# A change to a kernel

A Trainium2 kernel in raw Bass. Each change is traced through the code before it is run; then its result is given, and at the end why.

## The inputs

From the reference program:

~~~python
kernel_name = 'mk_hybrid_d1_jaxref_r4_5c9068'
~~~

The reference program's inputs, by name, type and shape:

~~~text
L0_attn_a_x: float32 [4, 1024, 256]
L0_attn_a_ln_gamma: float32 [256]
L0_attn_a_ln_beta: float32 [256]
L0_attn_a_w_qkv: float32 [256, 768]
L0_attn_a_b_qkv: float32 [768]
L0_attn_a_w_out: float32 [256, 256]
L0_attn_a_b_out: float32 [256]
L0_attn_b_Wk: float32 [64, 256]
L0_attn_b_Wv: float32 [64, 256]
L0_attn_b_Wq: float32 [64, 256]
L0_attn_b_Wo: float32 [256, 64]
L0_attn_b_ckw: float32 [64, 4]
L0_attn_b_ckb: float32 [64]
L0_attn_b_cvw: float32 [64, 4]
L0_attn_b_cvb: float32 [64]
L0_attn_b_cqw: float32 [64, 4]
L0_attn_b_cqb: float32 [64]
L0_attn_b_mW1: float32 [64, 64]
L0_attn_b_mW2: float32 [64, 64]
L0_attn_b_aW: float32 [64, 256]
L0_attn_b_ab: float32 [64]
L0_attn_b_eW: float32 [64, 256]
L0_attn_b_eb: float32 [64]
L0_attn_b_tW: float32 [64, 256]
L0_attn_b_tb: float32 [64]
L0_attn_b_norm_g: float32 [256]
L0_attn_b_gW: float32 [256, 256]
L0_attn_b_gb: float32 [256]
L0_ffn_weight: float32 [256, 256]
~~~

## The kernel

This version passes the check below. Parts that the changes do not touch are left out, as marked.

~~~python
from contextlib import ExitStack
import numpy as np
import concourse.bass as bass
from concourse import mybir
ALU = mybir.AluOpType
ACT = mybir.ActivationFunctionType
AX = mybir.AxisListType
F32 = mybir.dt.float32
F32R = mybir.dt.float32r
P = 128
B, T, C = 4, 1024, 256
TOK = B * T
H, HD = 16, 16
# ... lines 14 to 20 left out
class Steps:
    def __init__(self, eng, sem):
        self.eng, self.sem, self.base, self.k = eng, sem, 0, 0
    def at(self, base):
        self.base, self.k = base, 0
    def did(self, ins):
        self.k += 1
        ins.then_inc(self.sem, 1)
    def settle(self):
        self.eng.wait_ge(self.sem, self.base + self.k)
# ... lines 31 to 38 left out
def moments(dve, steps, src, stats, mv, ready, passed):
    n = src.shape[1]
    for i in range(n):
        steps.did(dve.bn_stats(stats[:, i, :], src[:, i, :]))
# ... lines 43 to 52 left out
SCALARS = (-0.5, LN_EPS, RMS_EPS, 1.0, 0.0)
S_MINUS_HALF, S_LN_EPS, S_RMS_EPS, S_ONE, S_ZERO = range(5)
def scalar(const, which, shape):
    col = const["scalars"][:, which:which + 1]
    for _ in shape[2:]:
        col = col.unsqueeze(len(col.shape))
    return col.to_broadcast(shape)
def inverse_deviation(pool, steps, var, const, tmp, rstd, ready):
    steps.did(pool.tensor_tensor(tmp, var, scalar(const, S_LN_EPS, tmp.shape), ALU.add))
    steps.settle()
    pool.tensor_tensor(rstd, tmp, scalar(const, S_MINUS_HALF, rstd.shape), ALU.pow).then_inc(ready, 1)
GH = 4
NG = B * H // GH
CG = GH * HD
QC = T // CHUNK
KT = T // P
PARTS = 2
PAIRS = 3
Q_PART = (0, 0, 1)
K_PART = (0, 1, 0)
HP = GH // 2
DATA_ROWS = PAIRS * HD
ROWS = P // 2
MROW = ROWS - 2
BASES = (0, P // 2)
STACK_LOADS = 16 * 2 * 2 * PAIRS
def r32(ap):
    return ap.bitcast(F32R)
SLOTS = 3
P_RING = 3
S_RING = 3
M_PAIRS = 2
M_MMS = GH * (CHUNK // P) * (T // CHUNK)
AHEAD = M_MMS // 2
def load_stacks(sp, qk_parts, stacks, g, slot):
    for qk, stack, part in ((0, stacks["q"], Q_PART), (1, stacks["k"], K_PART)):
        src = qk_parts[qk, bass.ds(g * CG, CG)].rearrange("(hp par d) a t -> par d a hp t", par=2, d=HD)
        for par, base in enumerate(BASES):
            for i in range(PAIRS):
                sp.dma_start(stack[slot][base + i * HD:base + (i + 1) * HD], src[par][:, part[i]]).then_inc(stacks["loaded"][slot], 16)
def project(nc, cols, rows, const, w, qk_parts, stacks, v_all, x_all):
    with ExitStack() as ctx:
        def sb(name, shape, dt=F32):
            return ctx.enter_context(nc.sbuf_tensor("p1_" + name, shape, dt))
        sems = []
        ctx.callback(retire, nc, sems)
        def sem(name):
            sems.append(nc.alloc_semaphore("p1_" + name))
            return sems[-1]
        wq = sb("wq", [P, CH, 3 * C])
        h, hT = sb("h", [P, 2, TPC, C]), sb("hT", [P, 2, CH, CHUNK])
        parts = sb("parts", [P, 2, 4, PARTS, CHUNK])
        stats, mv = sb("stats", [P, NCH, TPC, 6]), sb("mv", [P, NCH, TPC, 2])
        ln_mul, ln_add = sb("ln_mul", [P, 2]), sb("ln_add", [P, 2])
        tmp, rstd = sb("var_eps", [P, NCH, 2, TPC]), sb("rstd", [P, NCH, 2, TPC])
        shift, gain = sb("shift", [P, NCH, TPC]), sb("gain", [P, NCH, TPC])
        wt, size, small, ones = sb("wt", [P, CH, C]), sb("size", [P, CH, C]), sb("small", [P, 8]), sb("ones", [P, P])
        ps_t = ctx.enter_context(nc.psum_tensor("ps_t", [P, CH, CHUNK], F32))
        ps_qk = ctx.enter_context(nc.psum_tensor("ps_qk", [P, 4, CHUNK], F32))
        ps_v = ctx.enter_context(nc.psum_tensor("ps_v", [P, 2, 2, C], F32))
        x_in = [sem(f"x{n}_loaded") for n in range(NCH)]
        wq_in, wt_in, vec_in, rows_in, later_in = map(sem, ("w_qkv_loaded", "w_ffn_loaded", "columns_loaded", "rows_loaded", "later_weights"))
        consts, pool_own, ones_placed = map(sem, ("pool_constants", "pool_steps", "ones_placed"))
        row_sums, total, scale_taken, ternary_steps = map(sem, ("row_sums", "total", "scale_taken", "ternary_steps"))
        own, passed, var_ready, rstd_ready, sums_ready = map(sem, ("vector_steps", "passed", "variance", "rstd", "gain_and_shift"))
        h_ready, hT_turned, hT_ready, x_taken = map(sem, ("h", "hT_in_psum", "hT", "x_plus_y"))
        qk_ready, hi_ready, lo_ready, v_ready, v_taken = map(sem, ("qk_in_psum", "hi", "lo", "v_in_psum", "v_taken"))
        parts_out = [[sem(f"parts_{j}_stored_{k}") for j in range(4)] for k in ("even", "odd")]
        x_c = w["x"].rearrange("(n i p) c -> n p i c", i=TPC, p=P)
        tiles = lambda n: slice(TPC * n, TPC * n + TPC)
        block = ctx.enter_context(nc.Block())
        @block.sync
        def _(sp):
            for n in range(NCH):
                sp.dma_start(x_all[:, tiles(n)], x_c[n]).then_inc(x_in[n], 16)
            for name in ("w_out", "w_p", "w_gate"):
                sp.dma_start(const[name][:], w[name].rearrange("(g p) n -> p g n", p=P)).then_inc(later_in, 16)
            sp.dma_start(const["w_o"][LO], w["w_o"]).then_inc(later_in, 16)
            sp.wait_ge(consts, 11)
            for stack in stacks["k"]:
# ... lines 133 to 138 stand in the diff
                    for stored in parts_out[0] + parts_out[1]:
                        sp.wait_ge(stored, 16)
# ... lines 141 to 152 stand in the diff
                    sp.dma_start(dst, parts[:, n % 2, j]).then_inc(parts_out[n % 2][j], 16)
            sp.wait_ge(later_in, 16 * 4)
            sp.wait_ge(ones_placed, 16 * 2 * SLOTS * 3)
            for stored in parts_out[0] + parts_out[1]:
                sp.wait_ge(stored, 16 * NCH // 2)
        @block.gpsimd
        def _(pool):
            made = Steps(pool, consts)
            steps = Steps(pool, pool_own)
            ident, i2 = const["ident"], const["ident2"]
            for tile, value in ((ident[:], 0.0), (ones[:], 1.0), (ln_mul[:, 0:1], 1.0), (ln_mul[:, 1:2], 1.0 + LN_EPS),
                                (ln_add[:, 0:1], LN_EPS), (ln_add[:, 1:2], LN_EPS ** 2)):
                made.did(pool.memset(tile, value))
            for j, value in enumerate(SCALARS):
                made.did(pool.memset(const["scalars"][:, j:j + 1], value))
# ... lines 168 to 173 stand in the diff
                wide = lambda ap: ap.unsqueeze(2).to_broadcast([P, 2, TPC])
                steps.did(pool.tensor_tensor(tmp[:, n], v, wide(ln_mul[:]), ALU.mult))
                steps.settle()
                steps.did(pool.tensor_tensor(tmp[:, n], tmp[:, n], wide(ln_add[:]), ALU.add))
                steps.settle()
                pool.tensor_tensor(rstd[:, n], tmp[:, n], scalar(const, S_MINUS_HALF, [P, 2, TPC]), ALU.pow).then_inc(rstd_ready, 1)
                pool.wait_ge(rstd_ready, n + 1)
                pool.tensor_tensor(gain[:, n], rstd[:, n, 0], scalar(const, S_ONE, [P, TPC]), ALU.add).then_inc(sums_ready, 1)
                steps.did(pool.tensor_tensor(tmp[:, n, 0], mv[:, n, :, 0], rstd[:, n, 0], ALU.mult))
                steps.settle()
                pool.tensor_tensor(shift[:, n], scalar(const, S_ZERO, [P, TPC]), tmp[:, n, 0], ALU.subtract).then_inc(sums_ready, 1)
# ... lines 185 to 191 stand in the diff
                                        pattern=[[-1, P]], channel_multiplier=1))
            deviation(2)
            for lo in (0, HALF):
                part = slice(lo, lo + HALF)
                made.did(pool.affine_select(out=i2[part], in_=i2[part], compare_op=ALU.not_equal, fill=1.0, base=0,
                                            pattern=[[-1, HALF]], channel_multiplier=1))
                made.settle()
            made.did(pool.memset(const["ab_init"][LO], 1.0))
            for n in range(3, NCH):
                deviation(n)
            made.settle()
        @block.vector
        def _(dve):
            steps, ternary = Steps(dve, own), Steps(dve, ternary_steps)
            def norm(n):
                dve.wait_ge(x_in[n], 16)
                moments(dve, steps, x_all[:, tiles(n)], stats[:, n], mv[:, n], var_ready, passed)
            def put_h(n):
                dve.wait_ge(rstd_ready, n + 1)
                if n > 1:
                    dve.wait_ge(hT_turned, n - 1)
                normalise(dve, x_all[:, tiles(n)], mv[:, n], rstd[:, n, 1], h[:, n % 2], h_ready)
            def left(n, j):
                dve.wait_ge(hi_ready, 4 * n + j + 1)
                dve.scalar_tensor_tensor(out=r32(parts[:, n % 2, j, 1]), in0=ps_qk[:, j], scalar=cols[:, COL_BQK + j:COL_BQK + j + 1],
                                         in1=parts[:, n % 2, j, 0], op0=ALU.add, op1=ALU.subtract).then_inc(lo_ready, 1)
            def values(n):
                b, half = divmod(n, T // CHUNK)
                for i in range(2):
                    dve.wait_ge(v_ready, 2 * n + i + 1)
                    k = TPC * half + 2 * i
                    for t in range(2):
                        ins = dve.tensor_tensor(v_all[:, 4 * b:4 * b + 4, k + t], ps_v[:, i, t].rearrange("p (g c) -> p g c", g=4),
                                                rows[:, ROW_BV].rearrange("p (g c) -> p g c", g=4), ALU.add)
                    ins.then_inc(v_taken, 1)
            def ternary_weight():
                dve.wait_ge(total, 1)
                ternary.did(dve.tensor_scalar(small[:, 1:2], ps_v[:, 0, 0, 0:1], 1.0 / (C * C), 1e-5, ALU.mult, ALU.max))
                ternary.settle()
                dve.sem_inc(scale_taken, 1)
                ternary.did(dve.tensor_scalar(small[:, 2:3], small[:, 1:2], 0.5, None, ALU.mult))
                ternary.did(dve.tensor_scalar(small[:, 3:4], small[:, 1:2], -0.5, None, ALU.mult))
                ternary.settle()
                ternary.did(dve.tensor_scalar(size[:], wt[:], small[:, 2:3], small[:, 1:2], ALU.is_gt, ALU.mult))
                ternary.did(dve.tensor_scalar(const["ternary"][:], wt[:], small[:, 3:4], small[:, 1:2], ALU.is_lt, ALU.mult))
                ternary.settle()
                ternary.did(dve.tensor_tensor(const["ternary"][:], size[:], const["ternary"][:], ALU.subtract))
            norm(0)
            norm(1)
            put_h(0)
            norm(2)
            put_h(1)
            ternary_weight()
            dve.wait_ge(rows_in, 16)
            for n in range(NCH):
                if n + 3 < NCH:
                    norm(n + 3)
                left(n, 0)
                left(n, 1)
                if n + 2 < NCH:
                    put_h(n + 2)
                left(n, 2)
                left(n, 3)
                values(n)
            ternary.settle()
        @block.scalar
        def _(act):
            act.dma_start(cols[:], w["cols"]).then_inc(vec_in, 16)
            act.dma_start(wt[:], w["w_ffn"].rearrange("(g p) n -> p g n", p=P)).then_inc(wt_in, 16)
            act.dma_start(wq[:], w["w_qkv"].rearrange("(g p) n -> p g n", p=P)).then_inc(wq_in, 16)
            act.dma_start(rows[:].rearrange("p a c -> p (a c)"), w["row_vectors"].to_broadcast([P, 4 * C])).then_inc(rows_in, 16)
            def turned(n):
                act.wait_ge(hT_turned, n + 1)
                if n > 1:
                    act.wait_ge(v_ready, 2 * (n - 1))
                for c in range(CH):
                    ins = act.activation(hT[:, n % 2, c], ps_t[:, c], ACT.Identity, bias=cols[:, COL_BETA + c:COL_BETA + c + 1],
                                         scale=cols[:, COL_GAMMA + c:COL_GAMMA + c + 1])
                ins.then_inc(hT_ready, 1)
            def plus_y(n):
# ... lines 272 to 296 left out
        def _(pe):
# ... lines 298 to 322 left out
            pe.wait_ge(consts, 12)
# ... lines 324 to 339 left out
def load_heads(sp, oT, inverse, heads, n):
    b, half = divmod(n, T // CHUNK)
    at = slice(half * CHUNK, (half + 1) * CHUNK)
    for c in range(CH):
# ... lines 344 to 347 left out
        sp.dma_start(heads["inverse"][n % 2][:, c], sums.unsqueeze(1).to_broadcast([H // CH, HD, CHUNK])).then_inc(heads["loaded"][n % 2], 16)
# ... lines 349 to 352 left out
def attend(nc, rows, const, x_all, qk_parts, stacks, v_all, oT, inverse, heads):
    with ExitStack() as ctx:
        def sb(name, shape, dt=F32):
            return ctx.enter_context(nc.sbuf_tensor(name, shape, dt))
        def sem(name):
            return ctx.enter_context(nc.semaphore("p2_" + name))
        q_st, k_st, stack_in = stacks["q"], stacks["k"], stacks["loaded"]
# ... lines 360 to 384 left out
        def _(sp):
            def place_max(g, slot, qc):
# ... lines 387 to 390 left out
                rows_of = neg_rows[qc].rearrange("(a hp par t) q -> par a hp (t q)", a=2, hp=HP, par=2)
                for par, base in enumerate(BASES):
                    sp.dma_start(q_st[slot][base + MROW:base + ROWS, :, qc * CHUNK:(qc + 1) * CHUNK], rows_of[par]).then_inc(m_in[qc], 16)
# ... lines 394 to 396 left out
            def group(g, u, load_ahead=True, first=False, last=False):
                if load_ahead:
                    if not first:
                        sp.wait_ge(exp_done, EXPS * g + S_RING)
                    load_stacks(sp, qk_parts, stacks, g + 2, (u + 2) % SLOTS)
# ... lines 402 to 430 left out
        def _(pool):
# ... lines 432 to 439 left out
            for n in range(NCH):
                at = x_all[:, TPC * n:TPC * n + TPC]
                pool.tensor_tensor(at, at, rows[:, ROW_BOUT:ROW_BOUT + 1].to_broadcast([P, TPC, C]), ALU.add).then_inc(bias_added, 1)
# ... lines 443 to 447 left out
            pool.tensor_tensor(const["w_gate"][:], const["w_gate"][:], norm_g.to_broadcast([P, CH, C]), ALU.mult).then_inc(bias_added, 1)
# ... lines 449 to 480 left out
        def _(dve):
            steps = Steps(dve, own)
            def maxima(g, qc):
# ... lines 484 to 488 left out
                by_head = maxes[:].rearrange("p (hp t) kc par -> p hp t kc par", hp=HP)
                dve.wait_ge(m_taken, M_MMS // 2 * (half + 1))
                steps.did(dve.tensor_tensor(maxm[:].rearrange("p (hp par t) -> p hp t par", hp=HP, par=2), by_head[:, :, :, 0], by_head[:, :, :, 1], ALU.max))
                steps.settle()
                steps.did(dve.tensor_scalar(r32(neg[:, 0]), maxm[:], -1.0, None, ALU.mult))
                steps.settle()
                steps.did(dve.scalar_tensor_tensor(out=neg[:, 1], in0=maxm[:], scalar=-1.0, in1=neg[:, 0],
# ... lines 496 to 513 left out
        def _(pe):
            pe.sem_inc(pv_done, 2)
            def score_for_max(g, slot, qc, i):
# ... lines 517 to 519 left out
                hp, t, kc, base = i // 16, i // 4 % 4, i // 2 % 2, BASES[i % 2]
                q0 = qc * CHUNK + t * P
                ins = pe.matmul(ps_m[:, i // 2 % M_PAIRS, i % 2], r32(q_st[slot][base:base + MROW, hp, q0:q0 + P]),
                          r32(k_st[slot][base:base + MROW, hp, kc * CHUNK:(kc + 1) * CHUNK]), start=True, stop=True)
                if i % 2:
                    ins.then_inc(m_ready, 1)
            def score(g, slot, qc, kt, h):
# ... lines 527 to 529 left out
                pair, rows = h // 2, slice(BASES[h % 2], BASES[h % 2] + ROWS)
# ... lines 531 to 586 left out
HALF = 64
LO, HI = slice(0, HALF), slice(HALF, P)
MC = 128
NM = T // MC
SMALL_C, SMALL_E, SMALL_AB, SMALL_F, SMALL_THETA, SMALL_K2 = range(6)
HALO = 3
def mix(nc, const, cols, oT, inverse, heads, x_all, gate_all, mem):
    with ExitStack() as ctx:
        def sb(name, shape, dt=F32):
            return ctx.enter_context(nc.sbuf_tensor("p3_" + name, shape, dt))
        def sem(name):
            return ctx.enter_context(nc.semaphore("p3_" + name))
# ... lines 599 to 611 left out
        E, fz, kT = sb("E", [P, TPC, MC]), sb("fz", [P, TPC, MC]), sb("kT", [P, TPC, HALF])
        squares = sb("squares", [P, TPC, HALF])
        ab, C_, G, aqb = two("ab", [P, CHUNK]), two("C", [P, CHUNK]), two("G", [P, CHUNK]), two("aqb", [P, CHUNK])
        kce, vT, small = two("kce", [P, TPC, P]), two("vT", [P, TPC, HALF]), two("small", [P, TPC, 6])
        late, per_head = slice(B - 1, B), P // H
        late_sums = sb("late_sums", [P, T // per_head])
# ... lines 618 to 628 left out
        scanned, k2_ready, aqb_ready, kce_ready, zeros_set = map(sem, ("scans", "k_norms", "aqb", "kce", "zeros_set"))
# ... lines 630 to 686 left out
        def _(pool):
# ... lines 688 to 694 left out
            def memory_terms(n):
# ... lines 696 to 702 left out
                for j in range(2):
                    last = small[s][:, :, j:j + 1].to_broadcast([P, TPC, HALF])
                    ins = pool.tensor_tensor(kce[s][:, :, j * HALF:(j + 1) * HALF], kT[:], last, ALU.mult)
# ... lines 706 to 721 left out
        def _(act):
# ... lines 723 to 771 left out
            def keys_values(n):
# ... lines 773 to 779 left out
                kv = ps_p[:, 3].rearrange("p (i k d) -> p k i d", k=2, d=HALF)
# ... lines 781 to 813 left out
        def _(dve):
# ... lines 815 to 838 left out
            def tap(n, j):
# ... lines 840 to 844 left out
                for before, after, col, part in convolutions:
                    ins = dve.scalar_tensor_tensor(out=after[s][part], in0=before[s][part, j:j + CHUNK], scalar=cols[part, col + j:col + j + 1],
                                                   in1=after[s][part], op0=ALU.mult, op1=ALU.add)
                    if j < HALO:
                        steps_c.did(ins)
                    else:
                        ins.then_inc(conv, 1)
            def scan_decays(n):
                s = n % 2
                dve.wait_ge(gate_ready, 2 * n + 2)
                for i in range(TPC):
                    c = slice(i * MC, (i + 1) * MC)
                    dve.tensor_tensor_scan(fz[HI, i], eta[s][HI, c], const["zeros"][HI], 1.0, ALU.mult, ALU.add)
                    ins = dve.tensor_tensor_scan(E[:, i], eta[s][:, c], const["minus_ident"][:], 0.0, ALU.mult, ALU.add)
                steps_s.did(ins)
            def scan_keeps(n):
# ... lines 861 to 866 left out
                for i in range(TPC):
                    c = slice(i * MC, (i + 1) * MC)
                    dve.tensor_tensor_scan(ab[s][:, c], keep[s][:, c], fz[:, i], const["ab_init"][:, 0:1], ALU.mult, ALU.add)
                    ins = dve.tensor_tensor_scan(C_[s][:, c], keep[s][:, c], E[:, i], 0.0, ALU.mult, ALU.add)
                steps_s.did(ins)
# ... lines 872 to 913 left out
        def _(pe):
# ... lines 915 to 966 left out
            def gate_means(n):
                pe.wait_ge(p_taken, 3 * n + 3)
                for j, part in enumerate((LO, HI)):
                    pe.matmul(ps_p[:, j], const["mean"][part], sig_ea[part], start=True, stop=True).then_inc(mean_ready, 1)
# ... lines 971 to 984 left out
            def theta(n):
                pe.wait_ge(ln_ready, n + 1)
                pe.wait_ge(gate_ready, 2 * n + 2)
                for i in range(TPC):
                    c = slice(i * P, (i + 1) * P)
                    pe.matmul(ps_p[:, 1, i:i + 1], relu_t[HI, c], const["mean"][HI, 0:1], start=True, stop=False)
                    ins = pe.matmul(ps_p[:, 1, i:i + 1], sig_t[HI, c], const["minus_mean"][HI], start=False, stop=True)
# ... lines 992 to 1010 left out
def remember(nc, const, rows, w, mem, x_all, gate_all, out):
    with ExitStack() as ctx:
        def sb(name, shape, dt=F32):
            return ctx.enter_context(nc.sbuf_tensor("p4_" + name, shape, dt))
        def sem(name):
            return ctx.enter_context(nc.semaphore("p4_" + name))
        def two(name, shape):
            return [sb(f"{name}{s}", shape) for s in range(2)]
        kF, vF, vT, kce, small = two("kF", [P, B, MC]), two("vF", [P, B, MC]), two("vT", [P, B, HALF]), two("kce", [P, B, P]), two("small", [P, B, 6])
        aqb, G, C_, ab = two("aqb", [P, B, MC]), two("G", [P, B, MC]), two("C", [P, B, MC]), two("ab", [P, B, MC])
        ws1, ws2 = two("ws1", [P, B, P]), two("ws2", [P, B, P])
        aF, g1, g2 = two("aF", [P, B, MC]), two("g1", [P, B, 2, HALF]), two("g2", [P, B, 2, HALF])
        w_o, w_t = const["w_o"], const["ternary"]
        sgF, sgT, aT, ds, u = sb("sgF", [P, B, MC]), sb("sgT", [P, B, HALF]), sb("aT", [P, B, HALF]), sb("ds", [P, B, HALF]), sb("u", [P, B, HALF])
        w2 = sb("w2", [P, B, HALF])
        ace, mixer = sb("ace", [P, B, 2, HALF]), sb("mixer", [P, B, 2, HALF])
        eF, eT, dz = sb("eF", [P, B, MC]), sb("eT", [P, B, HALF]), sb("dz", [P, B, HALF])
        sq, sq_act = sb("sq", [P, B, HALF]), sb("sq_act", [P, 2, B, HALF])
# ... lines 1029 to 1038 left out
        NEAR = slice(0, B * HALF)
# ... lines 1040 to 1069 left out
        def _(sp):
# ... lines 1071 to 1086 left out
            for tile, name in ((ws1, "m1T"), (ws2, "m2T")):
                sp.dma_start(tile[0][LO].rearrange("p b (j n) -> p (b j) n", j=2),
                             w[name].unsqueeze(1).to_broadcast([HALF, 2 * B, HALF])).then_inc(w_in, 16)
# ... lines 1090 to 1099 left out
        def _(pe):
# ... lines 1101 to 1105 left out
            def c1(c):
# ... lines 1107 to 1111 left out
                each(lambda b: pe.matmul(bank[0][LO, cols(b, MC)], ws1[s][:, b, 0:HALF], kF[s][:, b], start=True, stop=True), z_ready)
                each(lambda b: pe.matmul(bank[1][:, cols(b, HALF)], kF[s][:, b], ws1[s][:, b, 0:HALF], start=True, stop=True), z_ready)
                if c:
                    pe.wait_ge(ws_ready, 2 * c)
                each(lambda b: pe.transpose(bank[2][:, cols(b, HALF)], ws2[s][LO, b], ident[LO, 0:HALF]), z_ready)
            def c2(c):
                s = c % 2
                pe.wait_ge(aF_ready, c + 1)
                each(lambda b: pe.matmul(bank[0][HI, cols(b, MC)], ws2[s][:, b, 0:HALF], aF[s][:, b], start=True, stop=True), p_ready)
                pe.wait_ge(sg_ready, 3 * c + 3)
                each(lambda b: pe.matmul(bank[2][:, cols(b, HALF)], aF[s][:, b], ws2[s][:, b, 0:HALF], start=True, stop=True), p_ready)
            def c3(c):
                pe.wait_ge(aT_ready, c + 1)
                pe.wait_ge(e_ready, 2 * c + 1)
                each(lambda b: pe.matmul(bank[1][:, cols(b, HALF)], eF[:, b], w2[:, b], start=True, stop=True), da_ready)
# ... lines 1127 to 1150 left out
            def o3(c):
# ... lines 1152 to 1154 left out
                for b in range(B):
                    o_b = bank[3][LO, cols(b, MC)]
                    pe.matmul(o_b, g2[s][:, b, 0], G2[:, b], start=True, stop=False)
                    ins = pe.matmul(o_b, ws2[s][:, b, 0:HALF], hab[:, b], start=False, stop=True)
# ... lines 1159 to 1251 left out
        def _(pool):
            def wide(ap):
                return ap.to_broadcast([P, B, HALF])
# ... lines 1255 to 1264 left out
            def left_sides(c):
# ... lines 1266 to 1269 left out
                ident2 = const["ident2"][:].unsqueeze(1).to_broadcast([P, B, HALF])
                for j in range(2):
                    pool.tensor_tensor(mixer[:, :, j], ident2, wide(small[s][:, :, 2 + j:3 + j]), ALU.mult)
                for j in range(2):
                    ins = pool.tensor_tensor(ace[:, :, j], aT[:], wide(small[s][:, :, j:j + 1]), ALU.mult)
# ... lines 1275 to 1282 left out
            def bias_gate(c):
                if c > 1:
                    pool.wait_ge(y_ready, c - 1)
                pool.tensor_tensor(gate_c[c], gate_c[c], rows[:, ROW_GB:ROW_GB + 1].to_broadcast([P, B, C]), ALU.add).then_inc(gate_ready, 1)
# ... lines 1287 to 1317 left out
        def _(dve):
# ... lines 1319 to 1336 left out
            def c3(c):
# ... lines 1338 to 1341 left out
                norm_steps.did(dve.scalar_tensor_tensor(out=norms[:, 2], in0=norms[:, 0], scalar=0.04, in1=norms[:, 1], op0=ALU.mult, op1=ALU.mult))
# ... lines 1343 to 1347 left out
                for b in range(B):
                    norm_steps.did(dve.tensor_tensor_reduce(sq[:, b], dz[:, b], dz[:, b], small[s][:, b, SMALL_K2:SMALL_K2 + 1], norms[:, 2, b:b + 1],
# ... lines 1350 to 1353 left out
                norm_steps.did(dve.scalar_tensor_tensor(out=factor[:], in0=norms[:, 5], scalar=1.0, in1=small[s][:, :, SMALL_THETA], op0=ALU.min, op1=ALU.mult))
                norm_steps.settle()
                for src, dst in ((dz, g1), (eT, g2)):
                    dve.tensor_tensor(dst[s][:], src[:].unsqueeze(2).to_broadcast([P, B, 2, HALF]),
                                      factor[:].unsqueeze(2).unsqueeze(3).to_broadcast([P, B, 2, HALF]), ALU.mult).then_inc(g_ready, 1)
# ... lines 1359 to 1366 left out
            def add_output(c):
# ... lines 1368 to 1370 left out
                for b in range(B):
                    ins = dve.scalar_tensor_tensor(out=gate_c[c][:, b], in0=ps_o[:, b // 2, b % 2], scalar=ms[:, 2, b:b + 1], in1=gate_c[c][:, b],
# ... lines 1373 to 1411 left out
def build(nc, t, out):
    with ExitStack() as ctx:
        def sb(name, shape, dt=F32):
            return ctx.enter_context(nc.sbuf_tensor(name, shape, dt))
# ... lines 1416 to 1418 left out
        const = {"ident": sb("ident", [P, P]), "minus_ident": sb("minus_ident", [P, P]), "ident2": sb("ident2", [P, HALF]),
                 "zeros": sb("zeros", [P, MC]), "mean": sb("mean", [P, P]), "scalars": sb("scalars", [P, len(SCALARS)]),
                 "ab_init": sb("ab_init", [P, 1]), "minus_mean": sb("minus_mean", [P, 1]), "ternary": sb("ternary", [P, CH, C]),
                 "w_out": sb("w_out", [P, CH, C]), "w_p": sb("w_p", [P, CH, 3 * P]), "w_gate": sb("w_gate", [P, CH, C]), "w_o": sb("w_o", [P, C])}
        qk_parts = dram("qk_parts", (2, B * C, PARTS, T))
        oT, inverse = dram("oT", (NG * P, T)), dram("inverse_sums", (B * H, T))
        heads = {"o": [sb(f"heads{i}", [P, CH, CHUNK]) for i in range(2)], "inverse": [sb(f"inverse{i}", [P, CH, CHUNK]) for i in range(2)],
                 "loaded": [ctx.enter_context(nc.semaphore(f"heads{i}_loaded")) for i in range(2)],
                 "divided": ctx.enter_context(nc.semaphore("heads_divided"))}
        with ExitStack() as attention:
            v_all = attention.enter_context(nc.sbuf_tensor("v_all", [P, NG, KT, CG], F32))
            stacks = {k: [attention.enter_context(nc.sbuf_tensor(f"{k}_stack{i}", [P, HP, T], F32)) for i in range(SLOTS)] for k in "qk"}
            stacks["loaded"] = [attention.enter_context(nc.semaphore(f"stack{i}_loaded")) for i in range(SLOTS)]
            project(nc, cols, rows, const, t, qk_parts, stacks, v_all, x_all)
            attend(nc, rows, const, x_all, qk_parts, stacks, v_all, oT, inverse, heads)
        mem = {"kv": dram("m_kv", (P, TOK)), "aqb": dram("m_aqb", (P, TOK)), "C": dram("m_C", (P, TOK)), "G": dram("m_G", (P, TOK)),
               "ab": dram("m_ab", (P, TOK)), "kce": dram("m_kce", (P, NT, P)), "vT": dram("m_vT", (P, NT, HALF)), "small": dram("m_small", (P, NT, 6))}
# ... lines 1436 to 1438 left out
_OUTS = [((B, T, C), "float32")]
def lay_out(inp):
    attn = lambda n: inp["L0_attn_a_" + n]
    memo = lambda n: inp["L0_attn_b_" + n]
    a = {"x": attn("x").reshape(TOK, C), "w_qkv": attn("w_qkv"), "w_out": attn("w_out"),
         "w_ffn": inp["L0_ffn_weight"].T, "w_gate": memo("gW").T, "w_o": memo("Wo").T, "m1T": memo("mW1").T, "m2T": memo("mW2").T,
         "w_p": np.concatenate([memo(n) for n in ("Wk", "Wv", "Wq", "tW", "eW", "aW")]).T}
    cols = np.zeros((P, NCOLS), np.float32)
    for v, at in ((attn("ln_gamma"), COL_GAMMA), (attn("ln_beta"), COL_BETA), (attn("b_qkv")[:2 * C], COL_BQK)):
        cols[:, at:at + v.size // P] = v.reshape(-1, P).T
# ... lines 1449 to 1471 left out
~~~

## The check

Each version is built for the chip and then run in the instruction-level simulator with its race detector on. The run must end, and the outputs must be finite and agree with the reference within bounds. A version can fail by a data race, a semaphore race, a deadlock, NaN or inf, wrong values, a read of memory that it has not written, or a refusal by the build. The simulator fills memory that was never written with NaN and refuses most reads of bytes that still belong to an earlier tile. The race detector takes semaphore waits and drains, with what follows from them, as order. Queue order serves between TensorE's matmuls and transposes, except in the row-tile case below; on another engine it does not order a compute instruction's write after an earlier compute instruction's read, whatever the distance. It also counts as data races, when nothing orders them, two engines on one PSUM bank and 32-partition quadrant, reads included; two matmuls from different row tiles of one tiling mode into one bank and quadrant; and two Pool instructions in which different Q7 cores both read or both write the same 16 partitions, the cores being counted from each operand's start partition. A wait on an engine's compute instruction covers its earlier compute instructions. Most reads of SBUF or PSUM bytes last written under another tensor's name are refused, padding included.

## Change 1, to the kernel above

~~~diff
--- before.py
+++ after.py
@@ -133,6 +133,11 @@
                 for base in BASES:
                     sp.dma_start(stack[base + MROW:base + ROWS].rearrange("p h (n t) -> p (h n) t", t=P),
                                  ones[0:ROWS - MROW].unsqueeze(1).to_broadcast([ROWS - MROW, HP * T // P, P])).then_inc(ones_placed, 16)
+                sp.wait_ge(consts, 13)
+                for stack in stacks["q"] + stacks["k"]:
+                    for base in BASES:
+                        sp.dma_start(stack[base + DATA_ROWS:base + MROW].rearrange("p h (n t) -> p (h n) t", t=P),
+                                     const["zeros"][0:MROW - DATA_ROWS].unsqueeze(1).to_broadcast([MROW - DATA_ROWS, HP * T // P, P])).then_inc(ones_placed, 16)
             for n in range(NCH):
                 b, half = divmod(n, T // CHUNK)
                 if n == 2:
@@ -141,12 +146,6 @@
                     load_stacks(sp, qk_parts, stacks, 0, 0)
                 if n == 3:
                     load_stacks(sp, qk_parts, stacks, 1, 1)
-                if n == 1:
-                    sp.wait_ge(consts, 13)
-                    for stack in stacks["q"] + stacks["k"]:
-                        for base in BASES:
-                            sp.dma_start(stack[base + DATA_ROWS:base + MROW].rearrange("p h (n t) -> p (h n) t", t=P),
-                                         const["zeros"][0:MROW - DATA_ROWS].unsqueeze(1).to_broadcast([MROW - DATA_ROWS, HP * T // P, P])).then_inc(ones_placed, 16)
                 for j in range(4):
                     sp.wait_ge(lo_ready, 4 * n + j + 1)
                     dst = qk_parts[j // 2, C * b + P * (j % 2):C * b + P * (j % 2) + P, :, half * CHUNK:(half + 1) * CHUNK]
@@ -168,6 +167,7 @@
             made.settle()
             made.did(pool.affine_select(out=ident[:], in_=ident[:], compare_op=ALU.not_equal, fill=1.0, base=0,
                                         pattern=[[-1, P]], channel_multiplier=1))
+            made.did(pool.memset(const["zeros"][:], 0.0))
             def deviation(n):
                 pool.wait_ge(var_ready, n + 1)
                 v = mv[:, n, :, 1].unsqueeze(1).to_broadcast([P, 2, TPC])
@@ -185,7 +185,7 @@
             made.settle()
             deviation(0)
             deviation(1)
-            for tile, value in ((const["zeros"], 0.0), (const["minus_ident"], 0.0), (i2, 0.0), (const["mean"], 1.0 / HALF), (const["minus_mean"], -1.0 / HALF), (const["ab_init"], 0.0)):
+            for tile, value in ((const["minus_ident"], 0.0), (i2, 0.0), (const["mean"], 1.0 / HALF), (const["minus_mean"], -1.0 / HALF), (const["ab_init"], 0.0)):
                 made.did(pool.memset(tile[:], value))
             made.settle()
             made.did(pool.affine_select(out=const["minus_ident"][:], in_=const["minus_ident"][:], compare_op=ALU.not_equal, fill=-1.0, base=0,
~~~

### Trace

1. The diff by hunk.
 - Hunk 1, sync block of `project`: adds `sp.wait_ge(consts, 13)` and a loop of zero-fill DMAs into `stacks["q"] + stacks["k"]`, source `const["zeros"]`, semaphore `ones_placed`.
 - Hunk 2: removes the same wait and fill from the `if n == 1:` branch of the `for n in range(NCH)` loop.
 - Hunk 3, Pool: adds `made.did(pool.memset(const["zeros"][:], 0.0))` after the `ident` affine_select.
 - Hunk 4, Pool: drops `const["zeros"]` from the later memset list.

2. Count of `consts`. Six memsets come from the first tuple list and five from `SCALARS`, so `made.k` is 11. The `ident` affine_select makes 12. The new memset makes 13. The later list now has five tiles, giving 14 to 18. Before the change `zeros` was the first of six, so it was also the 13th and the list also ended at 18. Every later count is therefore unchanged, and `sp.wait_ge(consts, 13)` still names the `zeros` memset.

3. Is `pe.wait_ge(consts, 12)` weakened, now that increment 13 can follow increment 12 with no settle between? Both come from Pool instructions. Value 12 is reached with the affine_select of `ident`, and the check's rule is that a wait on an engine's compute instruction covers its earlier compute instructions. Increment 13 stands after 12, so it does not replace it. The following `made.settle()` waits for 13 before `deviation(0)`. Nothing is lost for `ident`.

4. Neighbours of the new memset on Pool. The affine_select in front works on `ident` from partition 0; the memset writes `const["zeros"]`, a separate [128, 128] tensor, also from partition 0. Their bytes are disjoint and each core keeps its own partitions. Pool memset into SBUF is a legal operation, and `const["zeros"]` was memset by the same engine before. The Trainium skill warns that successive Pool instructions are not a barrier between Q7 cores, but the memset reads nothing, so no stale read arises here.

5. Could the earlier SP wait deadlock? The 13 Pool instructions ahead need only `made.settle()` on their own count of 11, and no `var_ready` or other foreign semaphore. SP has already issued the x loads and the weight loads. The wait is met without SP's further progress, so there is no cycle.

6. Shapes of the fill. `DATA_ROWS = 3 * 16 = 48`, `ROWS = 64`, `MROW = 62`. The destination is `stack[base + 48:base + 62]`, 14 rows, viewed as [14, 16, 128], because `HP * T // P = 2 * 1024 // 128 = 16`. The source is `zeros[0:14]` broadcast to [14, 16, 128]. These agree. The ones go to rows 62 and 63, and `load_stacks` writes rows 0 to 47 of each half, so the three kinds of write are disjoint from each other.

7. Where exactly does the fill sit? In the kernel `for stack in stacks["k"]:` is at 12 columns and `for base in BASES:` below it is at 16. The added `sp.wait_ge(consts, 13)` is at 16 and the added `for stack in stacks["q"] + stacks["k"]:` is at 16, while `for n in range(NCH):` returns to 12. The added lines are therefore the body of the outer `for stack in stacks["k"]` loop, after its two ones DMAs, and are not a sibling of that loop.

8. Running that loop with `SLOTS = 3`. Does rebinding `stack` in the inner loop end or skip the outer one? The outer `for` holds its own iterator over `stacks["k"]`, so it makes all three trips.
 - Trip 0: ones into k_stack0 (2 DMAs), then the wait on 13, then zeros into rows 48..61 and 112..125 of all six stacks: 12 DMAs.
 - Trip 1: ones into k_stack1 (2), the wait already met, then the same 12 destinations again.
 - Trip 2: ones into k_stack2 (2), then the same 12 destinations a third time.
 The total is 6 + 36 = 42 DMAs on `ones_placed`, which ends at 672.

9. What orders trip 1's zero DMA into q_stack0 rows 48..61 after trip 0's? Between them SP executes only `sp.wait_ge(consts, 13)`, a Pool count that trip 0 already needed, and other `dma_start` calls. No `sp.wait_ge(ones_placed, ...)` stands in the loop. The Trainium skill's DMA page states that two DMAs through the same engine and queue are not ordered: the earlier one may not have finished writing, and only its completion semaphore orders them. Two writes to the same SBUF bytes are thus in flight with nothing between them. Both write 0.0, so values would match, but the accesses are still unordered, for 12 destinations and three writers each.

10. The count at the end. `sp.wait_ge(ones_placed, 16 * 2 * SLOTS * 3)` waits for 288, which is 18 DMAs. Previously there were 6 + 12 = 18. Now 42 DMAs raise it, so 288 can be met by various mixtures of completions, and as many as 24 DMAs' worth of increments may be outstanding. That is a second fault: the wait no longer proves that every fill has landed, and different increments can meet it. TensorE reads of the stacks in `attend` rely on this kind of order; the deciding waits there are left out. `retire` is left out too, so how it treats the semaphore is not visible.

11. The removed block in hunk 2. Its only wait was `sp.wait_ge(consts, 13)`. The stores of `parts` keep their own `lo_ready` waits, and `load_stacks` at n == 2 keeps the `parts_out` waits. No order on `qk_parts` went with it.

12. Later readers of `const["zeros"]`. The DMA source reads follow the wait for 13, and no printed line writes `zeros` again. `scan_decays` reads it in a later phase, under the same name. That place is sound.

13. Weighing. The Pool half of the change keeps every count. The SP half lands inside a three-trip loop. The first fault met is the second trip's zero fill over bytes that the first trip's fill is still writing, with no wait between on any schedule. The ambiguous wait on `ones_placed` at 288 comes later in the SP stream. The forecast is a data race; a report of a semaphore race on `ones_placed` is the nearest alternative.

Verdict before the run: it fails with a data race (chance of passing: 6 in 100).

### Result

The version failed with a data race.

~~~text
RaceCondition: Single-core race (core 0)
WRITE(q_stack0) without proper synchronization with prior op WRITE(q_stack0) that updates p1_ones_placed to 48, but this WRITE only waited on p1_ones_placed >= 0. Both are SDMA packets (numbered per (queue, engine) ring, over the whole run, in the order their producers registered them): prior is packets on HWDGE queue of SP (qSPDynamicHW) engines 0,1,2,3,4,5,6,7,8,9,10,11,12,13 (#14 on engine 0); current is packets on HWDGE queue of SP (qSPDynamicHW) engines 0,1,2,3,4,5,6,7,8,9,10,11,12,13 (#28 on engine 0): same ring (engine 0), but no packet from #14 up to (not including) #28 carries DMB or  [cut]
Prior Instruction I-68 :  SP DMACopy wait:S[p1_pool_constants]>=13 out=[dt.float32@q_stack0_set+98304:[[2048, 14], [128, 16], [1, 128]]] in=[dt.float32@zeros_set:[[128, 14], [0, 16], [1, 128]]] queue=qSPDynamicHW mode=Copy oob_is_err=True cce_op=AluOpType.bypass single_packet=False ant_dge_precooked=False  update:S[p1_ones_placed]+=16
Current Instruction I-83 :  SP DMACopy wait:S[p1_pool_constants]>=13 out=[dt.float32@q_stack0_set+98304:[[2048, 14], [128, 16], [1, 128]]] in=[dt.float32@zeros_set:[[128, 14], [0, 16], [1, 128]]] queue=qSPDynamicHW mode=Copy oob_is_err=True cce_op=AluOpType.bypass single_packet=False ant_dge_precooked=False  update:S[p1_ones_placed]+=16
  Fil
~~~

## Why change 1 failed

Another version passed the same check. Against the failing version:

~~~diff
--- before.py
+++ after.py
@@ -133,11 +133,11 @@
                 for base in BASES:
                     sp.dma_start(stack[base + MROW:base + ROWS].rearrange("p h (n t) -> p (h n) t", t=P),
                                  ones[0:ROWS - MROW].unsqueeze(1).to_broadcast([ROWS - MROW, HP * T // P, P])).then_inc(ones_placed, 16)
-                sp.wait_ge(consts, 13)
-                for stack in stacks["q"] + stacks["k"]:
-                    for base in BASES:
-                        sp.dma_start(stack[base + DATA_ROWS:base + MROW].rearrange("p h (n t) -> p (h n) t", t=P),
-                                     const["zeros"][0:MROW - DATA_ROWS].unsqueeze(1).to_broadcast([MROW - DATA_ROWS, HP * T // P, P])).then_inc(ones_placed, 16)
+            sp.wait_ge(consts, 13)
+            for stack in stacks["q"] + stacks["k"]:
+                for base in BASES:
+                    sp.dma_start(stack[base + DATA_ROWS:base + MROW].rearrange("p h (n t) -> p (h n) t", t=P),
+                                 const["zeros"][0:MROW - DATA_ROWS].unsqueeze(1).to_broadcast([MROW - DATA_ROWS, HP * T // P, P])).then_inc(ones_placed, 16)
             for n in range(NCH):
                 b, half = divmod(n, T // CHUNK)
                 if n == 2:
~~~

The added fill sits in the body of `for stack in stacks["k"]:`, so it runs once per outer trip. With `SLOTS = 3`, each trip issues 2 ones DMAs and then 12 zero fills. On the first trip the ones bring `p1_ones_placed` to 32, and the first fill of `q_stack0` (I-68) brings it to 48. The second trip issues the same fill as I-83, 15 instructions later (12 fills, 2 ones, 1 wait) and 14 ring packets later (#14 to #28). Its only wait is `sp.wait_ge(consts, 13)`, a Pool count that was already met. Offset 98304 is 48 * 2048, the row `DATA_ROWS`.

The rule comes from the Trainium skill's DMA page and from the message: sharing a queue or engine does not order two DMAs' writes to the same bytes; a wait on the first one's completion semaphore does.

The repair moves the wait and the fill loop out of the outer loop. Each region is then filled once and 18 DMAs give exactly 288, which is a cure. In the starting kernel `if n == 1:` made the fill run once.

On a chip the reported pair is unordered too, but both write 0.0 to the same bytes, so that pair alone changes no value. The weakened final wait could in principle pass early; its effect was not run.

The trace in hindsight. The forecast was right. Steps 7 to 9 decided it: the indentation, the three trips and the absence of any `ones_placed` wait between them. The result confirms the same pair, the first fill of `q_stack0` and its second-trip repeat.

Recounted: 14 DMAs per trip, 42 in all, 672 at the end, against 288 for 18. The `consts` counts of 13 and 18 hold as well. 

The second fault of step 10 was not reported. The passing version does not have it, since 6 + 12 DMAs give exactly 288. Step 10 left the `attend` waits and `retire` open because those lines are left out. The pass of the other version supports steps 2 to 5 on the Pool move and the earlier wait.

To carry over. When a block of DMAs is moved next to a loop, read its indentation and multiply out the trips: check that no destination is written twice without a completion wait between, and that the number of increments still equals the final wait.
